# A change to a kernel

A Trainium2 kernel in raw Bass. Each change is traced through the code before it is run; then its result is given, and at the end why.

## The inputs

From the reference program:

~~~python
kernel_name = 'mk_xattn_ffn_d1_seqx_r4_3669d0'
~~~

The reference program's inputs, by name, type and shape:

~~~text
x: float32 [2, 512, 1024]
ctx_4096: float32 [2, 1024, 1024]
L0_xattn_x1_scale: float32 [1]
L0_xattn_x1_zp: float32 [1]
L0_xattn_x2_scale: float32 [1]
L0_xattn_x2_zp: float32 [1]
L0_ffn_W_base: float32 [1024, 1024]
L0_ffn_b_base: float32 [1024]
L0_ffn_W_router: float32 [8, 1024]
L0_ffn_A_stack: float32 [8, 16, 1024]
L0_ffn_B_stack: float32 [8, 1024, 16]
~~~

## The kernel

This version passes the check below. Parts that the changes do not touch are left out, as marked.

~~~python
from contextlib import ExitStack
import concourse.bass as bass
from concourse import mybir
P = 128
ALU = mybir.AluOpType
ACT = mybir.ActivationFunctionType
AX = mybir.AxisListType
F32 = mybir.dt.float32
F32R = mybir.dt.float32r
F16 = mybir.dt.float16
BF16 = mybir.dt.bfloat16
U8 = mybir.dt.uint8
I32 = mybir.dt.int32
U32 = mybir.dt.uint32
OFFSET = 1024.0
OFFSET_PAIR = 0x64006400
MIDDLE = 128.0
EPS = 1e-5
Y_SCALE = 1024.0
W_TOP = 16384.0
FLOOR = 1e-30
EXPONENT = 0x7F800000
RSQRT_SEED = float(0x5F3759DF)
SCALING = 2.0
def xattn_ffn(nc, x, ctx_kv, quant, w_t, bias, ar_t, b_t, out):
    B, S, D = x.shape
    T = B * S // P
    K = D // P
    ER = b_t.shape[0]
    EX = 8
    RANK = ER // EX
    AR = ar_t.shape[1] // K
    H = 512
# ... lines 34 to 39 stand in the diff
    x_tiles = x.rearrange("b (t p) d -> (b t) p d", p=P)
    out_tiles = out.rearrange("b (t p) d -> (b t) p d", p=P)
    ctx_tiles = ctx_kv.rearrange("b (k p) n -> (b k) p n", p=P)
    w_tiles = w_t.rearrange("(k p) n -> k p n", p=P)
    with ExitStack() as stack:
        def sb(name, shape, dt):
            return stack.enter_context(nc.sbuf_tensor(name, shape, dt))
        def sem(name):
            return stack.enter_context(nc.semaphore(name))
        xs = sb("xs", [P, T, D], F32)
        stage = sb("stage", [P, RING, D], F32)
        a2 = sb("a2", [P, N, D], F16)
        a1 = sb("a1", [P, T, D], F16)
        a1_t = sb("a1_t", [P, 4, K, P], F16)
        corr = sb("corr", [P, B, D], F32)
        bias_sb = sb("bias_sb", [P, D], F32)
        b_raw = sb("b_raw", [P, D], F32)
        w_hi = sb("w_hi", [P, K, D], F16)
        w_lo = sb("w_lo", [P, K, D], F16)
        ar_raw = sb("ar_raw", [P, K, AR], F32)
# ... lines 60 to 66 left out
        junk = sb("junk", [P, 2, D], BF16)
        hc = sb("hc", [P, ER], F32)
        hct_hi = sb("hct_hi", [P, P], F32R)
        hct_lo = sb("hct_lo", [P, P], F32R)
        ident = sb("ident", [P, P], F32)
        ident16 = sb("ident16", [P, P], F16)
        ones16 = sb("ones16", [P, 3 * P], F16)
        ones_b = sb("ones_b", [P, P], BF16)
        diag = sb("diag", [P, 3, P], BF16)
        expert_i = sb("expert_i", [P, EX], I32)
        expert = sb("expert", [P, EX], F32)
# ... lines 78 to 82 left out
        mvy = sb("mvy", [P, T, 2], F32)
        mvx = sb("mvx", [P, T, 2], F32)
        bnx = sb("bnx", [P, T, 2, 6], F32)
# ... lines 86 to 95 stand in the diff
        rowsum = sb("rowsum", [P, T], F32)
        row_term = sb("row_term", [P, T], F32)
        y_scale = sb("y_scale", [P, T], F32)
        y_bias = sb("y_bias", [P, T], F32)
# ... lines 100 to 104 left out
        c2 = sb("c2", [P, EX], F32)
        cw = sb("cw", [P, EX], F32)
        ps = stack.enter_context(nc.psum_tensor("ps", [P, 8, H], F32))
# ... lines 108 to 127 stand in the diff
        stage_in = [sem(f"stage_in{r}") for r in range(RING)]
        ar_in, b_in, bias_in = sem("ar_in"), sem("b_in"), sem("bias_in")
        stored = sem("stored")
        ident_ready, iota_ready, ident16_ready, ones_ready = (sem(n) for n in ("ident_ready", "iota_ready",
                                                                              "ident16_ready", "ones_ready"))
        a1_filled, a1_rest_filled, a2_first_filled, a2_filled = sem("a1_filled"), sem("a1_rest_filled"), sem("a2_first_filled"), sem("a2_filled")
        consts_ready = sem("consts_ready")
        vec_step = sem("vec_step")
        x_scaled, x_measured, x_quantised = (sem(n) for n in ("x_scaled", "x_measured", "x_quantised"))
# ... lines 137 to 148 stand in the diff
        y_scaled, y_ready, y_transposed = sem("y_scaled"), sem("y_ready"), sem("y_transposed")
        first_half_hi, first_half_lo = sem("first_half_hi"), sem("first_half_lo")
        yt_hi_ready, yt_lo_ready = sem("yt_hi_ready"), sem("yt_lo_ready")
        ar_done = sem("ar_done")
# ... lines 153 to 195 stand in the diff
            for i, (start, end) in enumerate(LAST_PIECES):
                sp.wait_ge(out_summed, T + i)
                sp.dma_start(out_tiles[T - 1][:, start:end], xs[:, T - 1, start:end]).then_inc(stored, 16)
            sp.wait_ge(stored, 16 * (T - 1 + len(LAST_PIECES)))
        @block.gpsimd
        def _(pool):
# ... lines 202 to 204 left out
            def then(ins):
                steps[0] += 1
                ins.then_inc(pool_step, 1)
                pool.wait_ge(pool_step, steps[0])
# ... lines 209 to 217 left out
            def scale_x(first, last):
                w = slice(first, last)
                pool.wait_ge(x_measured, last)
                inverse = inverse_roots(mvx, w)
                then(nc.gpsimd.tensor_scalar(q_scale[:, w], inverse, inv_s[:, 0:1], None, ALU.mult))
# ... lines 223 to 236 stand in the diff
                                    base=0, pattern=[[-1, P]], channel_multiplier=1).then_inc(ident_ready, 1)
            then(nc.gpsimd.memset(minus_half[:, :], -0.5))
            fill(a2[:, 4:8, :]).then_inc(a2_filled, 1)
            nc.gpsimd.iota(expert_i[:, :], pattern=[[1, EX]], base=0, channel_multiplier=0).then_inc(iota_ready, 1)
            fill(a1[:, 4:8, :]).then_inc(a1_rest_filled, 1)
            fill(a2[:, 8:16, :]).then_inc(a2_filled, 1)
# ... lines 243 to 253 stand in the diff
                if n < 4:
# ... lines 255 to 261 stand in the diff
                act.wait_ge(colsum_done, b + 1)
                nc.scalar.activation(corr[:, b, :].rearrange("p (h n) -> p h n", h=NH),
                                     ps[:, COLSUM_BANK:COLSUM_BANK + NH, :], ACT.Identity,
                                     bias=col_bias, scale=col_scale).then_inc(corr_ready, 1)
            def sum_row(t):
                act.wait_ge(x_quantised, t + 1)
                act.wait_ge(peaks_act, PEAKS)
                if t >= 2:
                    act.wait_ge(rows_summed, t - 1)
                nc.scalar.activation(junk[:, t % 2, :], a1[:, t, :], ACT.Copy, bias=-OFFSET - MIDDLE,
                                     accum_out=rowsum[:, t:t + 1]).then_inc(rows_summed, 1)
            def peaks_ar():
                act.wait_ge(ar_in, 16)
                nc.scalar.activation(junk[:, 0, :].rearrange("p (k c) -> p k c", k=K), ar_raw[:, :, 0:ER], ACT.Abs,
# ... lines 276 to 294 stand in the diff
                act.wait_ge(b_in, 16)
# ... lines 296 to 303 stand in the diff
                act.wait_ge(y_transposed, 1)
                for h, ready in ((0, first_half_hi), (1, yt_hi_ready)):
                    nc.scalar.activation(yt_hi[:, 0, h * K // 2:(h + 1) * K // 2, :].rearrange("p k c -> p (k c)"),
                                         ps[:, YT_BANKS.start + h, :], ACT.Copy).then_inc(ready, 1)
            def split_yt(t):
                act.wait_ge(y_transposed, t + 1)
                nc.scalar.activation(yt_hi[:, t % 2, :, :].rearrange("p (h k) c -> p h (k c)", h=2),
                                     ps[:, YT_BANKS, :], ACT.Copy).then_inc(yt_hi_ready, 1)
            def gate_weight(t):
                act.wait_ge(gate_diff, t + 1)
# ... lines 314 to 362 stand in the diff
        @block.vector
        def _(dve):
            steps = [0]
            def then(ins):
# ... lines 367 to 377 stand in the diff
            def statistics_x(t):
                dve.wait_ge(x0_half if t == 0 else x_in[t], 16)
                nc.vector.bn_stats(bnx[:, t, 0, :], xs[:, t, 0:H])
                dve.wait_ge(x_in[t], 16)
                then(nc.vector.bn_stats(bnx[:, t, 1, :], xs[:, t, H:D]))
                nc.vector.bn_aggr(mvx[:, t, :], bnx[:, t, :, :].rearrange("p a b -> p (a b)")).then_inc(x_measured, 1)
# ... lines 384 to 402 left out
            def quantise_x(t):
                if t == 4:
                    dve.wait_ge(a1_rest_filled, 1)
                dve.wait_ge(x_scaled, t + 1)
                nc.vector.tensor_scalar(low_bytes(a1[:, t, :]), xs[:, t, :], q_scale[:, t:t + 1],
                                        q_bias[:, t:t + 1], ALU.mult, ALU.add).then_inc(x_quantised, 1)
            def take_a1t(t):
                dve.wait_ge(a1_transposed, t + 1)
                if t >= 4:
                    dve.wait_ge(stage1_done, t - 3)
                nc.vector.tensor_scalar(a1_t[:, t % 4, :, :].rearrange("p k c -> p (k c)"),
                                        ps[:, a1_bank(t), :].bitcast(F16), minus_centre, None,
                                        ALU.add).then_inc(a1t_ready, 1)
            def sum_x1(t):
                dve.wait_ge(stage1_done, t + 1)
                dve.wait_ge(x_quantised, t + 1)
                nc.vector.scalar_tensor_tensor(
                    out=xs[:, t, :].rearrange("p (h n) -> p h n", h=NH),
# ... lines 421 to 465 stand in the diff
                                               in1=w_hi[:, k, :], op0=ALU.mult,
                                               op1=ALU.subtract).then_inc(w_lo_ready, 1)
            def split_b():
                dve.wait_ge(b_hi_ready, 1)
                nc.vector.tensor_tensor(b_lo[:, :], b_raw[:, :], b_hi[:, :].bitcast(F32),
                                        ALU.subtract).then_inc(b_lo_ready, 1)
            def split_first_yt():
                for h, hi_ready, lo_ready in ((0, first_half_hi, first_half_lo), (1, yt_hi_ready, yt_lo_ready)):
                    part = (slice(None), 0, slice(h * K // 2, (h + 1) * K // 2))
                    dve.wait_ge(hi_ready, 1)
                    nc.vector.tensor_tensor(yt_lo[part].rearrange("p k c -> p (k c)"), ps[:, YT_BANKS.start + h, :],
                                            yt_hi[part].rearrange("p k c -> p (k c)"),
                                            ALU.subtract).then_inc(lo_ready, 1)
            def split_yt(t):
                def halves(a):
                    return a.rearrange("p (h k) c -> p h (k c)", h=2)
                dve.wait_ge(yt_hi_ready, t + 1)
# ... lines 483 to 489 stand in the diff
                                        ALU.subtract).then_inc(gate_diff, 1)
                then(nc.vector.max_index(top_i[:, :], top[:, :], logits))
# ... lines 492 to 494 left out
                then(nc.vector.reciprocal(gate[:, 3:4], gate[:, 2:3]))
                nc.vector.tensor_scalar(c1[:, :], expert[:, :], top_f[:, 0:1], gate[:, 3:4], ALU.is_equal, ALU.mult)
                then(nc.vector.tensor_scalar(gate[:, 4:5], gate[:, 1:2], gate[:, 3:4], None, ALU.mult))
# ... lines 498 to 519 stand in the diff
                nc.vector.scalar_tensor_tensor(
                    out=xs[:, t, :].rearrange("p (h n) -> p h n", n=H),
                    in0=ps[:, OUT_BANK[t % 2]:OUT_BANK[t % 2] + NH, :], scalar=w_undo,
                    in1=xs[:, t, :].rearrange("p (h n) -> p h n", n=H),
# ... lines 524 to 531 stand in the diff
            nc.vector.reciprocal(inv_s[:, 0:1], prm[:, 0:1])
            nc.vector.reciprocal(inv_s[:, 2:3], prm[:, 2:3]).then_inc(consts_ready, 1)
# ... lines 534 to 540 left out
            nc.vector.tensor_scalar(row_shift, centre_1, MIDDLE, -float(D), ALU.subtract, ALU.mult)
            then(nc.vector.tensor_scalar(row_scale, z2c, s12, -1.0, ALU.mult, ALU.mult))
# ... lines 543 to 550 stand in the diff
            statistics_x(1)
            take_a1t(0)
            statistics_x(2)
# ... lines 554 to 616 stand in the diff
                dve.wait_ge(out_done, T + start // H)
                nc.vector.scalar_tensor_tensor(
                    out=xs[:, last, start:end],
                    in0=ps[:, OUT_BANK[1] + start // H, start % H:start % H + end - start],
                    scalar=w_undo, in1=xs[:, last, start:end],
# ... lines 622 to 631 stand in the diff
                last.then_inc(a1_transposed, 1)
            def column_sums(b, k):
                pe.wait_ge(ctx_ready, b * K + k + 1)
                for h in range(NH):
                    last = nc.tensor.matmul(ps[:, COLSUM_BANK + h, :], ones16[:, 0:P],
                                            a2[:, b * K + k, h * H:(h + 1) * H], start=k == 0, stop=k == K - 1)
                if k == K - 1:
                    last.then_inc(colsum_done, 1)
            def product(t, k):
                n = t // TB * K + k
                pe.wait_ge(ctx_ready, n + 1)
                for h in range(NH):
                    last = nc.tensor.matmul(ps[:, s1_bank(t) + h, :], a1_t[:, t % 4, k, :],
# ... lines 645 to 650 stand in the diff
                for k in range(K):
                    last = nc.tensor.transpose(ps[:, bank + k // 4, (k % 4) * P:(k % 4 + 1) * P],
                                               y[:, k * P:(k + 1) * P], ident[:, :])
# ... lines 654 to 662 stand in the diff
                    nc.tensor.matmul(dst, yt_hi[:, p, k, :], ar_lo[:, k, :], start=False, stop=False)
                    last = nc.tensor.matmul(dst, yt_lo[:, p, k, :], ar_hi[:, k, :], start=False, stop=k == K - 1)
                last.then_inc(ar_done, 1)
            def lora(t, halves=range(NH), stop=False):
                pe.wait_ge(hct_lo_ready, t + 1)
                for part, rhs in ((hct_hi, b_hi), (hct_hi, b_lo), (hct_lo, b_hi)):
                    for h in halves:
                        ins = nc.tensor.matmul(ps[:, OUT_BANK[t % 2] + h, :], part[:, :], rhs[:, h * H:(h + 1) * H],
# ... lines 671 to 748 stand in the diff
            last = T - 1
            pe.wait_ge(yt_lo_ready, T)
            narrow(last)
            pe.wait_ge(out_summed, last - 1)
# ... lines 753 to 758 left out
def kernel(x, ctx_4096, L0_xattn_x1_scale, L0_xattn_x1_zp, L0_xattn_x2_scale, L0_xattn_x2_zp,
# ... lines 760 to 763 left out
    D = x.shape[-1]
    experts, rank, _ = L0_ffn_A_stack.shape
# ... lines 766 to 783 left out
~~~

## The check

Each version is built for the chip and then run in the instruction-level simulator with its race detector on. The run must end, and the outputs must be finite and agree with the reference within bounds. A version can fail by a data race, a semaphore race, a deadlock, NaN or inf, wrong values, a read of memory that it has not written, or a refusal by the build. The simulator fills memory that was never written with NaN and refuses most reads of bytes that still belong to an earlier tile. The race detector takes semaphore waits and drains, with what follows from them, as order. Queue order serves between TensorE's matmuls and transposes, except in the row-tile case below; on another engine it does not order a compute instruction's write after an earlier compute instruction's read, whatever the distance. It also counts as data races, when nothing orders them, two engines on one PSUM bank and 32-partition quadrant, reads included; two matmuls from different row tiles of one tiling mode into one bank and quadrant; and two Pool instructions in which different Q7 cores both read or both write the same 16 partitions, the cores being counted from each operand's start partition. A wait on an engine's compute instruction covers its earlier compute instructions. Most reads of SBUF or PSUM bytes last written under another tensor's name are refused, padding included.

## Change 1, to the kernel above

~~~diff
--- before.py
+++ after.py
@@ -34,6 +34,7 @@
     NH = D // H
     N = B * K
     WARM_UP = 24
+    KEEP_WARM = (2, 5, 3)
     RING = 8
     TB = T // B
     assert ER == P and AR == ER + EX and NH == 2 and K == RING and T == 8 and B == 2
@@ -86,10 +87,11 @@
         rsx = sb("rsx", [P, 5, T], F32)
         minus_half = sb("minus_half", [P, T], F32)
         root = sb("root", [P, 3, T], F32)
-        peak = sb("peak", [P, 2 + K], F32)
+        peak = sb("peak", [P, 2 + K // 2], F32)
         top_w = sb("top_w", [P, 1], F32)
         power = sb("power", [P, 3], F32)
         scale = sb("scale", [P, 3], F32)
+        root_scale = sb("root_scale", [P, 3], F32)
         ar_undo = sb("ar_undo", [P, 1], F32)
         q_scale = sb("q_scale", [P, T], F32)
         q_bias = sb("q_bias", [P, T], F32)
@@ -108,20 +110,20 @@
         (s12, d1, z2c, col_scale, col_bias, row_scale, row_shift, centre_1, minus_centre, den_scale,
          w_undo, ratio) = (con[:, i:i + 1] for i in range(12))
         def s1_bank(t):
-            return 2 * (t % 2)
+            return 2 * (t % 2) if t < TB else 6
         def a1_bank(t):
-            return 4 + t % 2
+            return 4 + t % 2 if t < TB else 3
         def low_bytes(tile):
             return tile.bitcast(U8)[:, 0:2 * D:2]
+        def ar_bank(t):
+            return 3 if t == 1 else 2
         COLSUM_BANK = 6
-        PEAK_BANK = 6
-        PEAK_W_BANK = 4
+        WARM_BANK = 5
+        PEAK_BANK = 4
         YT_BANKS = slice(6, 8)
-        OUT_BANK = [0, 4]
-        AR_BANK = 2
-        HCT = slice(256, 256 + P)
+        OUT_BANK = [4, 0]
         LAST_PIECES = ((0, H), (H, H + H // 2), (H + H // 2, D))
-        PEAKS = 2 + K
+        PEAKS = 2 + K // 2
         quant_in = sem("quant_in")
         x0_half = sem("x0_half")
         x_in = [sem(f"x_in{t}") for t in range(T)]
@@ -137,12 +139,11 @@
         a1_transposed, a1t_ready = sem("a1_transposed"), sem("a1t_ready")
         ctx_ready = sem("ctx_ready")
         stage1_done, x1_summed = sem("stage1_done"), sem("x1_summed")
-        colsum_done, corr_ready, x1_ready = sem("colsum_done"), sem("corr_ready"), sem("x1_ready")
+        colsum_done, corr_ready = sem("colsum_done"), sem("corr_ready")
+        x1_ready, x1_pool_ready = sem("x1_ready"), sem("x1_pool_ready")
         rows_summed = sem("rows_summed")
-        ar_diag_ready, ar_peaks_done = sem("ar_diag_ready"), sem("ar_peaks_done")
-        ar_scale_ready, ar_hi_ready, ar_lo_ready = sem("ar_scale_ready"), sem("ar_hi_ready"), sem("ar_lo_ready")
-        peaks_act = sem("peaks_act")
-        w_diag_ready, w_peaks_done, w_scale_ready = sem("w_diag_ready"), sem("w_peaks_done"), sem("w_scale_ready")
+        peaks_act, diag_ready, peaks_done = sem("peaks_act"), sem("diag_ready"), sem("peaks_done")
+        scale_ready, ar_hi_ready, ar_lo_ready = sem("scale_ready"), sem("ar_hi_ready"), sem("ar_lo_ready")
         w_hi_ready, w_lo_ready = sem("w_hi_ready"), sem("w_lo_ready")
         b_hi_ready, b_lo_ready = sem("b_hi_ready"), sem("b_lo_ready")
         y_measured, pool_step = sem("y_measured"), sem("pool_step")
@@ -153,43 +154,45 @@
         gate_diff, gate_exp, hc_ready = sem("gate_diff"), sem("gate_exp"), sem("hc_ready")
         hc_transposed, hct_hi_ready, hct_lo_ready = sem("hc_transposed"), sem("hct_hi_ready"), sem("hct_lo_ready")
         out_done, bias_added, out_summed = sem("out_done"), sem("bias_added"), sem("out_summed")
-        def staged(n):
-            return stage_in[n % RING], 16 * (n // RING + 1)
+        def ctx_staged(n):
+            return stage_in[n % RING], 16 if n < K else 48
+        def w_staged(k):
+            return stage_in[k], 32
         block = stack.enter_context(nc.Block())
         @block.sync
         def _(sp):
             def load_x(t):
                 sp.dma_start(xs[:, t, :], x_tiles[t]).then_inc(x_in[t], 16)
-            def load_staged(n):
-                if n >= RING:
-                    sp.wait_ge(ctx_ready, n - RING + 1)
-                src = ctx_tiles[n] if n < N else w_tiles[n - N]
-                sp.dma_start(stage[:, n % RING, :], src).then_inc(stage_in[n % RING], 16)
+            def load_ctx(n):
+                if n >= K:
+                    sp.wait_ge(w_lo_ready, n - K + 1)
+                sp.dma_start(stage[:, n % RING, :], ctx_tiles[n]).then_inc(stage_in[n % RING], 16)
+            def load_w(k):
+                sp.wait_ge(ctx_ready, k + 1)
+                sp.dma_start(stage[:, k, :], w_tiles[k]).then_inc(stage_in[k], 16)
             sp.dma_start(xs[:, 0, 0:H], x_tiles[0][:, 0:H]).then_inc(x0_half, 16)
             sp.dma_start(xs[:, 0, H:D], x_tiles[0][:, H:D]).then_inc(x_in[0], 16)
             for n in range(3):
-                load_staged(n)
+                load_ctx(n)
             load_x(1)
-            load_staged(3)
-            load_staged(4)
+            load_ctx(3)
+            load_ctx(4)
             load_x(2)
-            load_staged(5)
-            load_staged(6)
+            load_ctx(5)
+            load_ctx(6)
             load_x(3)
-            load_staged(7)
+            load_ctx(7)
+            sp.dma_start(ar_raw[:, :, :].rearrange("p k c -> p (k c)"), ar_t).then_inc(ar_in, 16)
+            for k in range(K):
+                load_w(k)
             load_x(4)
+            sp.dma_start(b_raw[:, :], b_t).then_inc(b_in, 16)
+            sp.dma_start(bias_sb[:, :], bias.partition_broadcast(P)).then_inc(bias_in, 16)
             load_x(5)
-            for n in range(8, 12):
-                load_staged(n)
             load_x(6)
             load_x(7)
-            for n in range(12, N):
-                load_staged(n)
-            sp.dma_start(ar_raw[:, :, :].rearrange("p k c -> p (k c)"), ar_t).then_inc(ar_in, 16)
-            for n in range(N, N + K):
-                load_staged(n)
-            sp.dma_start(b_raw[:, :], b_t).then_inc(b_in, 16)
-            sp.dma_start(bias_sb[:, :], bias.partition_broadcast(P)).then_inc(bias_in, 16)
+            for n in range(K, N):
+                load_ctx(n)
             for t in range(T - 1):
                 sp.wait_ge(out_summed, t + 1)
                 sp.dma_start(out_tiles[t], xs[:, t, :]).then_inc(stored, 16)
@@ -223,14 +226,32 @@
                 then(nc.gpsimd.tensor_tensor(root[:, 2, w], mvx[:, w, 0], q_scale[:, w], ALU.mult))
                 nc.gpsimd.tensor_scalar(q_bias[:, w], root[:, 2, w], -1.0, prm[:, 1:2], ALU.mult,
                                         ALU.add).then_inc(x_scaled, last - first)
-            def scale_y(first, last):
-                w = slice(first, last)
-                pool.wait_ge(y_measured, last)
+            def scale_y(t):
+                w = slice(t, t + 1)
+                pool.wait_ge(y_measured, t + 1)
                 inverse = inverse_roots(mvy, w)
                 then(nc.gpsimd.tensor_scalar(y_scale[:, w], inverse, Y_SCALE, None, ALU.mult))
                 then(nc.gpsimd.tensor_tensor(root[:, 2, w], mvy[:, w, 0], y_scale[:, w], ALU.mult))
-                nc.gpsimd.tensor_scalar(y_bias[:, w], root[:, 2, w], -1.0, None,
-                                        ALU.mult).then_inc(y_scaled, last - first)
+                nc.gpsimd.tensor_scalar(y_bias[:, w], root[:, 2, w], -1.0, None, ALU.mult).then_inc(y_scaled, 1)
+            def make_y(t):
+                pool.wait_ge(y_scaled, t + 1)
+                if t > 0:
+                    pool.wait_ge(y_transposed, t)
+                nc.gpsimd.tensor_scalar(y[:, :], xs[:, t, :], y_scale[:, t:t + 1], y_bias[:, t:t + 1], ALU.mult,
+                                        ALU.add).then_inc(y_ready, 1)
+            def add_corr(t):
+                pool.wait_ge(x1_summed, t + 1)
+                pool.wait_ge(corr_ready, t // TB + 1)
+                nc.gpsimd.tensor_tensor(xs[:, t, :], xs[:, t, :], corr[:, t // TB, :],
+                                        ALU.add).then_inc(x1_pool_ready, 1)
+            def add_bias(t):
+                pool.wait_ge(rows_summed, t + 1)
+                then(nc.gpsimd.tensor_scalar(row_term[:, t:t + 1], rowsum[:, t:t + 1], row_shift, row_scale,
+                                             ALU.add, ALU.mult))
+                pool.wait_ge(y_ready, t + 1)
+                pool.wait_ge(bias_in, 16)
+                then(nc.gpsimd.tensor_scalar(xs[:, t, :], xs[:, t, :], 1.0, row_term[:, t:t + 1], ALU.mult, ALU.add))
+                nc.gpsimd.tensor_tensor(xs[:, t, :], xs[:, t, :], bias_sb[:, :], ALU.add).then_inc(bias_added, 1)
             nc.gpsimd.memset(ident[:, :], 0.0).then_inc(ident_ready, 1)
             pool.wait_ge(ident_ready, 1)
             nc.gpsimd.affine_select(out=ident[:, :], in_=ident[:, :], compare_op=ALU.not_equal, fill=1.0,
@@ -243,11 +264,25 @@
             pool.wait_ge(consts_ready, 1)
             scale_x(1, 2)
             scale_x(2, 4)
-            scale_x(4, 6)
-            scale_x(6, 8)
-            scale_y(0, 2)
+            scale_y(0)
+            make_y(0)
+            scale_y(1)
+            make_y(1)
+            add_corr(2)
+            add_corr(3)
+            scale_y(2)
+            add_bias(0)
+            scale_x(4, 5)
+            scale_y(3)
+            add_bias(1)
             for t in range(2, T):
-                scale_y(t, t + 1)
+                if 3 <= t < T - 1:
+                    scale_y(t + 1)
+                add_bias(t)
+                if t + 3 < T:
+                    scale_x(t + 3, t + 4)
+                if t + 2 < T:
+                    add_corr(t + 2)
         @block.scalar
         def _(act):
             def quantise_ctx(n):
@@ -255,7 +290,7 @@
                     act.wait_ge(a2_first_filled, n // 2 + 1)
                 elif n in (4, 8):
                     act.wait_ge(a2_filled, n // 4)
-                act.wait_ge(*staged(n))
+                act.wait_ge(*ctx_staged(n))
                 nc.scalar.activation(low_bytes(a2[:, n, :]), stage[:, n % RING, :], ACT.Identity,
                                      bias=prm[:, 3:4], scale=inv_s[:, 2:3]).then_inc(ctx_ready, 1)
             def make_corr(b):
@@ -276,19 +311,19 @@
                                      accum_out=peak[:, 0:1]).then_inc(peaks_act, 1)
                 nc.scalar.activation(junk[:, 1, 0:K * EX].rearrange("p (k c) -> p k c", k=K), ar_raw[:, :, ER:AR],
                                      ACT.Abs, accum_out=peak[:, 1:2]).then_inc(peaks_act, 1)
-            def peak_w(k):
-                act.wait_ge(*staged(N + k))
-                act.wait_ge(peaks_act, k + 1)
-                nc.scalar.activation(junk[:, k % 2, :], stage[:, k, :], ACT.Abs,
-                                     accum_out=peak[:, 2 + k:3 + k]).then_inc(peaks_act, 1)
+            def peak_of_two_w(i):
+                act.wait_ge(*w_staged(2 * i))
+                act.wait_ge(*w_staged(2 * i + 1))
+                act.wait_ge(peaks_act, i + 2)
+                nc.scalar.activation(junk[:, :, :], stage[:, 2 * i:2 * i + 2, :], ACT.Abs,
+                                     accum_out=peak[:, 2 + i:3 + i]).then_inc(peaks_act, 1)
             def split_ar():
-                act.wait_ge(ar_scale_ready, 1)
+                act.wait_ge(scale_ready, 1)
                 for cols, i in ((slice(0, ER), 0), (slice(ER, AR), 1)):
                     nc.scalar.activation(ar_hi[:, :, cols], ar_raw[:, :, cols], ACT.Identity,
                                          scale=scale[:, i:i + 1]).then_inc(ar_hi_ready, 1)
             def split_w(k):
-                act.wait_ge(*staged(N + k))
-                act.wait_ge(w_scale_ready, 1)
+                act.wait_ge(scale_ready, 1)
                 nc.scalar.activation(w_hi[:, k, :], stage[:, k, :], ACT.Identity,
                                      scale=scale[:, 2:3]).then_inc(w_hi_ready, 1)
             def split_b():
@@ -296,8 +331,7 @@
                 nc.scalar.activation(b_hi[:, :], b_raw[:, :], ACT.Copy).then_inc(b_hi_ready, 1)
             def make_y(t):
                 act.wait_ge(y_scaled, t + 1)
-                if t > 0:
-                    act.wait_ge(y_transposed, t)
+                act.wait_ge(y_transposed, t)
                 nc.scalar.activation(y[:, :], xs[:, t, :], ACT.Identity, bias=y_bias[:, t:t + 1],
                                      scale=y_scale[:, t:t + 1]).then_inc(y_ready, 1)
             def split_first_yt():
@@ -314,49 +348,43 @@
                 nc.scalar.activation(gate[:, 1:2], gate[:, 0:1], ACT.Exp, scale=ar_undo[:, 0:1]).then_inc(gate_exp, 1)
             def split_hct(t):
                 act.wait_ge(hc_transposed, t + 1)
-                nc.scalar.activation(hct_hi[:, :], ps[:, AR_BANK, HCT], ACT.Copy).then_inc(hct_hi_ready, 1)
+                nc.scalar.activation(hct_hi[:, :], ps[:, ar_bank(t), 0:P], ACT.Copy).then_inc(hct_hi_ready, 1)
             act.dma_start(prm[:, :], quant.partition_broadcast(P)).then_inc(quant_in, 16)
             act.wait_ge(ones_ready, 1)
             nc.scalar.activation(gate[:, 0:1], ones16[:, 0:1], ACT.Copy)
             act.wait_ge(quant_in, 16)
             act.wait_ge(consts_ready, 1)
-            for n in range(8):
+            for n in range(K):
                 quantise_ctx(n)
+            peaks_ar()
             act.wait_ge(consts_ready, 2)
             make_corr(0)
-            for n in range(8, N):
+            for i in range(K // 2):
+                peak_of_two_w(i)
+            split_first_yt()
+            for k in range(K):
+                split_w(k)
+            split_yt(1)
+            split_ar()
+            split_b()
+            for n in range(K, K + 6):
                 quantise_ctx(n)
-            peaks_ar()
-            for k in range(4):
-                peak_w(k)
+            gate_weight(0)
+            for n in range(K + 6, N):
+                quantise_ctx(n)
+            split_hct(0)
+            make_y(2)
+            gate_weight(1)
+            sum_row(0)
+            split_yt(2)
+            split_hct(1)
             make_corr(1)
-            peak_w(4)
-            make_y(0)
-            for k in range(5, K):
-                peak_w(k)
-            split_ar()
-            split_first_yt()
-            split_w(0)
-            split_w(1)
-            split_w(2)
-            make_y(1)
-            split_w(3)
-            split_w(4)
-            split_w(5)
-            gate_weight(0)
-            split_w(6)
-            split_w(7)
-            split_b()
-            split_yt(1)
-            split_hct(0)
-            sum_row(0)
             sum_row(1)
-            for t in range(1, T):
+            for t in range(2, T):
+                gate_weight(t)
                 if t + 1 < T:
                     make_y(t + 1)
-                gate_weight(t)
-                if t + 1 < T:
-                    sum_row(t + 1)
+                sum_row(t)
                 split_hct(t)
                 if t + 1 < T:
                     split_yt(t + 1)
@@ -367,11 +395,14 @@
                 steps[0] += 1
                 ins.then_inc(vec_step, 1)
                 dve.wait_ge(vec_step, steps[0])
+            def add_corr(t):
+                dve.wait_ge(x1_summed, t + 1)
+                dve.wait_ge(corr_ready, 1)
+                nc.vector.tensor_tensor(xs[:, t, :], xs[:, t, :], corr[:, 0, :], ALU.add).then_inc(x1_ready, 1)
+                dve.wait_ge(x1_ready, t + 1)
             def statistics_y(t):
-                dve.wait_ge(x1_summed, t + 1)
-                dve.wait_ge(corr_ready, t // TB + 1)
-                nc.vector.tensor_tensor(xs[:, t, :], xs[:, t, :], corr[:, t // TB, :], ALU.add).then_inc(x1_ready, 1)
-                dve.wait_ge(x1_ready, t + 1)
+                if t >= 2:
+                    dve.wait_ge(x1_pool_ready, t - 1)
                 nc.vector.bn_stats(bny[:, t, 0, :], xs[:, t, 0:H])
                 then(nc.vector.bn_stats(bny[:, t, 1, :], xs[:, t, H:D]))
                 nc.vector.bn_aggr(mvy[:, t, :], bny[:, t, :, :].rearrange("p a b -> p (a b)")).then_inc(y_measured, 1)
@@ -421,45 +452,30 @@
                     in0=ps[:, s1_bank(t):s1_bank(t) + 2, :], scalar=s12,
                     in1=xs[:, t, :].rearrange("p (h n) -> p h n", h=NH),
                     op0=ALU.mult, op1=ALU.add).then_inc(x1_summed, 1)
-            def spread(peaks, i):
-                return nc.vector.tensor_scalar(diag[:, i, :], ident16[:, :], peaks, None, ALU.mult)
-            def to_powers(first, last):
-                some = slice(first, last)
-                then(nc.vector.tensor_scalar(power[:, some], power[:, some], FLOOR, None, ALU.max))
-                then(nc.vector.tensor_scalar(power[:, some].bitcast(I32), power[:, some].bitcast(I32), EXPONENT, None,
+            def spread_peaks():
+                dve.wait_ge(peaks_act, PEAKS)
+                then(nc.vector.tensor_reduce(top_w[:, :], peak[:, 2:PEAKS], AX.X, ALU.max))
+                for i, peaks in enumerate((peak[:, 0:1], peak[:, 1:2], top_w[:, :])):
+                    nc.vector.tensor_scalar(diag[:, i, :], ident16[:, :], peaks, None, ALU.mult).then_inc(diag_ready, 1)
+            def make_scales():
+                dve.wait_ge(peaks_done, 1)
+                then(nc.vector.tensor_reduce(power[:, :], ps[:, PEAK_BANK, 0:3 * P].rearrange("p (g n) -> p g n", g=3),
+                                             AX.X, ALU.max))
+                then(nc.vector.tensor_scalar(power[:, :], power[:, :], FLOOR, None, ALU.max))
+                then(nc.vector.tensor_scalar(power[:, :].bitcast(I32), power[:, :].bitcast(I32), EXPONENT, None,
                                              ALU.bitwise_and))
-                then(nc.vector.reciprocal(scale[:, some], power[:, some]))
-            def peaks_ar():
-                dve.wait_ge(peaks_act, 2)
-                spread(peak[:, 0:1], 0)
-                spread(peak[:, 1:2], 1).then_inc(ar_diag_ready, 1)
-            def scale_ar():
-                dve.wait_ge(ar_peaks_done, 1)
-                then(nc.vector.tensor_reduce(power[:, 0:2], ps[:, PEAK_BANK, 0:2 * P].rearrange("p (g n) -> p g n", g=2),
-                                             AX.X, ALU.max))
-                to_powers(0, 2)
+                then(nc.vector.reciprocal(root_scale[:, :], power[:, :]))
+                nc.vector.tensor_scalar(scale[:, :], root_scale[:, :], W_TOP, None, ALU.mult).then_inc(scale_ready, 1)
                 nc.vector.tensor_scalar(ar_undo[:, :], power[:, 1:2], 1.0 / (W_TOP * Y_SCALE), None, ALU.mult)
-                then(nc.vector.tensor_scalar(ratio, scale[:, 0:1], 1.0 / SCALING, None, ALU.mult))
-                nc.vector.tensor_scalar(scale[:, 0:2], scale[:, 0:2], W_TOP, None, ALU.mult).then_inc(ar_scale_ready, 1)
-                dve.wait_ge(ar_scale_ready, 1)
+                then(nc.vector.tensor_scalar(ratio, root_scale[:, 0:1], 1.0 / SCALING, None, ALU.mult))
+                nc.vector.tensor_scalar(w_undo, power[:, 2:3], 1.0 / (W_TOP * Y_SCALE), None, ALU.mult)
+                then(nc.vector.tensor_scalar(den_scale, power[:, 2:3], ratio, None, ALU.mult))
             def split_ar():
                 dve.wait_ge(ar_hi_ready, 2)
                 for cols, i in ((slice(0, ER), 0), (slice(ER, AR), 1)):
                     nc.vector.scalar_tensor_tensor(out=ar_lo[:, :, cols], in0=ar_raw[:, :, cols],
                                                    scalar=scale[:, i:i + 1], in1=ar_hi[:, :, cols],
                                                    op0=ALU.mult, op1=ALU.subtract).then_inc(ar_lo_ready, 1)
-            def peaks_w():
-                dve.wait_ge(peaks_act, PEAKS)
-                then(nc.vector.tensor_reduce(top_w[:, :], peak[:, 2:2 + K], AX.X, ALU.max))
-                spread(top_w[:, :], 2).then_inc(w_diag_ready, 1)
-            def scale_w():
-                dve.wait_ge(w_peaks_done, 1)
-                then(nc.vector.tensor_reduce(power[:, 2:3], ps[:, PEAK_W_BANK, 0:P], AX.X, ALU.max))
-                to_powers(2, 3)
-                nc.vector.tensor_scalar(w_undo, power[:, 2:3], 1.0 / (W_TOP * Y_SCALE), None, ALU.mult)
-                nc.vector.tensor_scalar(den_scale, power[:, 2:3], ratio, None, ALU.mult)
-                nc.vector.tensor_scalar(scale[:, 2:3], scale[:, 2:3], W_TOP, None, ALU.mult).then_inc(w_scale_ready, 1)
-                dve.wait_ge(w_scale_ready, 1)
             def split_w(k):
                 dve.wait_ge(w_hi_ready, k + 1)
                 nc.vector.scalar_tensor_tensor(out=w_lo[:, k, :], in0=stage[:, k, :], scalar=scale[:, 2:3],
@@ -483,7 +499,7 @@
                 nc.vector.tensor_tensor(halves(yt_lo[:, t % 2, :, :]), ps[:, YT_BANKS, :],
                                         halves(yt_hi[:, t % 2, :, :]), ALU.subtract).then_inc(yt_lo_ready, 1)
             def gate_tile(t):
-                logits = ps[:, AR_BANK, ER:AR]
+                logits = ps[:, ar_bank(t), ER:AR]
                 dve.wait_ge(ar_done, t + 1)
                 then(nc.vector.max(top[:, :], logits))
                 nc.vector.tensor_scalar(gate[:, 0:1], top[:, 1:2], top[:, 0:1], None,
@@ -498,22 +514,16 @@
                 then(nc.vector.tensor_scalar(c2[:, :], expert[:, :], top_f[:, 1:2], gate[:, 4:5],
                                              ALU.is_equal, ALU.mult))
                 then(nc.vector.tensor_tensor(cw[:, :], c1[:, :], c2[:, :], ALU.add))
+                if t > 0:
+                    dve.wait_ge(hc_transposed, t)
                 nc.vector.tensor_tensor(hc[:, :].rearrange("p (e r) -> p e r", e=EX),
-                                        ps[:, AR_BANK, 0:ER].rearrange("p (e r) -> p e r", e=EX),
+                                        ps[:, ar_bank(t), 0:ER].rearrange("p (e r) -> p e r", e=EX),
                                         cw[:, :].unsqueeze(2).to_broadcast([P, EX, RANK]),
                                         ALU.mult).then_inc(hc_ready, 1)
             def split_hct(t):
                 dve.wait_ge(hct_hi_ready, t + 1)
-                nc.vector.tensor_tensor(hct_lo[:, :], ps[:, AR_BANK, HCT], hct_hi[:, :].bitcast(F32),
+                nc.vector.tensor_tensor(hct_lo[:, :], ps[:, ar_bank(t), 0:P], hct_hi[:, :].bitcast(F32),
                                         ALU.subtract).then_inc(hct_lo_ready, 1)
-            def add_bias(t):
-                dve.wait_ge(rows_summed, t + 1)
-                then(nc.vector.tensor_scalar(row_term[:, t:t + 1], rowsum[:, t:t + 1], row_shift, row_scale,
-                                             ALU.add, ALU.mult))
-                dve.wait_ge(y_ready, t + 1)
-                dve.wait_ge(bias_in, 16)
-                nc.vector.scalar_tensor_tensor(out=xs[:, t, :], in0=xs[:, t, :], scalar=row_term[:, t:t + 1],
-                                               in1=bias_sb[:, :], op0=ALU.add, op1=ALU.add).then_inc(bias_added, 1)
             def sum_out(t):
                 dve.wait_ge(out_done, t + 1)
                 dve.wait_ge(bias_added, t + 1)
@@ -524,8 +534,11 @@
                     op0=ALU.mult, op1=ALU.add).then_inc(out_summed, 1)
             nc.vector.memset(ones16[:, :], 1.0).then_inc(ones_ready, 1)
             nc.vector.memset(ones_b[:, :], 1.0).then_inc(ones_ready, 1)
-            for tile, first, filled in ((a2, 0, a2_first_filled), (a1, 0, a1_filled), (a2, 2, a2_first_filled),
-                                        (a1, 2, a1_filled)):
+            nc.vector.memset(a2[:, 0:2, :].rearrange("p t d -> p (t d)").bitcast(U32),
+                             OFFSET_PAIR).then_inc(a2_first_filled, 1)
+            dve.wait_ge(ident_ready, 2)
+            nc.vector.tensor_copy(ident16[:, :], ident[:, :]).then_inc(ident16_ready, 1)
+            for tile, first, filled in ((a1, 0, a1_filled), (a2, 2, a2_first_filled), (a1, 2, a1_filled)):
                 nc.vector.memset(tile[:, first:first + 2, :].rearrange("p t d -> p (t d)").bitcast(U32),
                                  OFFSET_PAIR).then_inc(filled, 1)
             dve.wait_ge(quant_in, 16)
@@ -543,8 +556,6 @@
             then(nc.vector.tensor_scalar(col_scale, d1, s12, None, ALU.mult))
             nc.vector.tensor_scalar(col_bias, col_scale, z2c, -float(D), ALU.mult, ALU.mult).then_inc(consts_ready, 1)
             dve.wait_ge(a1_filled, 2)
-            dve.wait_ge(ident_ready, 2)
-            nc.vector.tensor_copy(ident16[:, :], ident[:, :]).then_inc(ident16_ready, 1)
             statistics_x(0)
             scale_first_x()
             quantise_x(0)
@@ -554,63 +565,56 @@
             quantise_x(1)
             statistics_x(3)
             take_a1t(1)
+            dve.wait_ge(iota_ready, 1)
+            nc.vector.tensor_copy(expert[:, :], expert_i[:, :])
             sum_x1(0)
             quantise_x(2)
             take_a1t(2)
+            add_corr(0)
+            statistics_y(0)
             quantise_x(3)
-            statistics_x(4)
-            statistics_x(5)
             sum_x1(1)
             take_a1t(3)
+            sum_x1(2)
+            spread_peaks()
+            make_scales()
+            split_first_yt()
+            add_corr(1)
+            statistics_y(1)
+            sum_x1(3)
+            for k in range(4):
+                split_w(k)
+            split_yt(1)
+            split_ar()
+            for k in range(4, K):
+                split_w(k)
+            statistics_y(2)
+            gate_tile(0)
+            split_b()
+            statistics_x(4)
+            split_hct(0)
+            statistics_y(3)
+            gate_tile(1)
             quantise_x(4)
-            quantise_x(5)
-            sum_x1(2)
-            take_a1t(4)
-            statistics_x(6)
-            statistics_x(7)
-            sum_x1(3)
-            statistics_y(0)
-            statistics_y(1)
-            quantise_x(6)
-            quantise_x(7)
-            take_a1t(5)
-            peaks_ar()
-            sum_x1(4)
-            take_a1t(6)
-            scale_ar()
-            sum_x1(5)
-            peaks_w()
-            scale_w()
-            take_a1t(7)
-            sum_x1(6)
-            split_first_yt()
-            split_w(0)
-            split_w(1)
-            sum_x1(7)
-            split_w(2)
-            split_ar()
-            split_w(3)
-            split_w(4)
-            dve.wait_ge(iota_ready, 1)
-            then(nc.vector.tensor_copy(expert[:, :], expert_i[:, :]))
-            gate_tile(0)
-            split_w(5)
-            statistics_y(2)
-            split_w(6)
-            split_w(7)
-            split_b()
-            split_yt(1)
-            split_hct(0)
-            add_bias(0)
-            for t in range(1, T):
+            split_yt(2)
+            split_hct(1)
+            sum_out(0)
+            for t in range(2, T):
                 gate_tile(t)
+                if t + 2 < T:
+                    take_a1t(t + 2)
                 sum_out(t - 1)
+                if t + 3 < T:
+                    statistics_x(t + 3)
+                if t + 2 < T:
+                    sum_x1(t + 2)
                 split_hct(t)
-                add_bias(t)
+                if t + 3 < T:
+                    quantise_x(t + 3)
+                if t + 1 < T:
+                    split_yt(t + 1)
                 if t + 2 < T:
                     statistics_y(t + 2)
-                if t + 1 < T:
-                    split_yt(t + 1)
             last = T - 1
             dve.wait_ge(bias_added, T)
             for start, end in LAST_PIECES:
@@ -622,10 +626,15 @@
                     op0=ALU.mult, op1=ALU.add).then_inc(out_summed, 1)
         @block.tensor
         def _(pe):
+            def keep_warm(n):
+                for _ in range(n):
+                    nc.tensor.matmul(ps[:, WARM_BANK, 0:3 * P], ones16[:, 0:P], ones16[:, :], start=True, stop=True)
             def transpose_a1(t):
                 pe.wait_ge(x_quantised, t + 1)
-                if t >= 2:
-                    pe.wait_ge(a1t_ready, t - 1)
+                if t == TB:
+                    pe.wait_ge(x1_summed, TB)
+                elif t >= 2:
+                    pe.wait_ge(a1t_ready, t - 1 if t < TB else t)
                 bank = ps[:, a1_bank(t), :].bitcast(F16)
                 for k in range(K):
                     last = nc.tensor.transpose(bank[:, k * P:(k + 1) * P], a1[:, t, k * P:(k + 1) * P], ident16[:, :])
@@ -645,6 +654,11 @@
                                             a2[:, n, h * H:(h + 1) * H], start=k == 0, stop=k == K - 1)
                 if k == K - 1:
                     last.then_inc(stage1_done, 1)
+            def late_product(t):
+                pe.wait_ge(a1t_ready, t + 1)
+                pe.wait_ge(corr_ready, 2)
+                for k in range(K):
+                    product(t, k)
             def transpose_y(t):
                 pe.wait_ge(y_ready, t + 1)
                 bank = YT_BANKS.start
@@ -654,9 +668,9 @@
                 last.then_inc(y_transposed, 1)
             def transpose_hc(t):
                 pe.wait_ge(hc_ready, t + 1)
-                nc.tensor.transpose(ps[:, AR_BANK, HCT], hc[:, :], ident[:, :]).then_inc(hc_transposed, 1)
+                nc.tensor.transpose(ps[:, ar_bank(t), 0:P], hc[:, :], ident[:, :]).then_inc(hc_transposed, 1)
             def narrow(t):
-                dst = ps[:, AR_BANK, 0:AR]
+                dst = ps[:, ar_bank(t), 0:AR]
                 p = t % 2
                 for k in range(K):
                     nc.tensor.matmul(dst, yt_hi[:, p, k, :], ar_hi[:, k, :], start=k == 0, stop=False)
@@ -671,78 +685,91 @@
                                                start=False, stop=stop and part is hct_lo)
                 if stop:
                     ins.then_inc(out_done, 1)
-            def wide(t, k, stop, halves=range(NH)):
+            def wide(t, k, stop, halves=range(NH), parts=(0, 1, 2)):
                 p = t % 2
                 hi, lo = yt_hi[:, p, k, :], yt_lo[:, p, k, :]
-                for part, rhs in ((hi, w_hi), (hi, w_lo), (lo, w_hi)):
+                every = ((hi, w_hi), (hi, w_lo), (lo, w_hi))
+                for i in parts:
+                    part, rhs = every[i]
                     for h in halves:
                         ins = nc.tensor.matmul(ps[:, OUT_BANK[p] + h, :], part, rhs[:, k, h * H:(h + 1) * H],
-                                               start=k == 0 and part is hi and rhs is w_hi, stop=stop and part is lo)
+                                               start=k == 0 and i == 0, stop=stop and i == 2)
                 if stop:
                     ins.then_inc(out_done, 1)
             pe.wait_ge(ones_ready, 2)
             for _ in range(WARM_UP):
                 nc.tensor.matmul(ps[:, COLSUM_BANK, 0:3 * P], ones16[:, 0:P], ones16[:, :], start=True, stop=True)
             column_sums(0, 0)
+            keep_warm(KEEP_WARM[0])
             column_sums(0, 1)
+            keep_warm(KEEP_WARM[1])
             pe.wait_ge(ident16_ready, 1)
             transpose_a1(0)
             column_sums(0, 2)
-            for t in range(T):
+            keep_warm(KEEP_WARM[2])
+            for t in range(TB):
                 pe.wait_ge(a1t_ready, t + 1)
                 if t >= 2:
                     pe.wait_ge(x1_summed, t - 1)
                 for k in range(K):
-                    if t == T - 2 and k == 6:
-                        pe.wait_ge(w_diag_ready, 1)
-                        nc.tensor.matmul(ps[:, PEAK_W_BANK, 0:P], ones_b[:, :], diag[:, 2, :],
-                                         start=True, stop=True).then_inc(w_peaks_done, 1)
+                    if t == TB - 1 and k == 3:
+                        pe.wait_ge(diag_ready, 3)
+                        nc.tensor.matmul(ps[:, PEAK_BANK, 0:3 * P], ones_b[:, :],
+                                         diag[:, :, :].rearrange("p g n -> p (g n)"),
+                                         start=True, stop=True).then_inc(peaks_done, 1)
                     product(t, k)
                     if t == 0 and k >= 3:
                         column_sums(0, k)
-                    if t == TB:
-                        if k == 0:
-                            pe.wait_ge(corr_ready, 1)
-                        column_sums(1, k)
-                    if t == TB + 1 and k == 6:
-                        pe.wait_ge(corr_ready, 2)
-                        pe.wait_ge(ar_diag_ready, 1)
-                        nc.tensor.matmul(ps[:, PEAK_BANK, 0:2 * P], ones_b[:, :],
-                                         diag[:, 0:2, :].rearrange("p g n -> p (g n)"),
-                                         start=True, stop=True).then_inc(ar_peaks_done, 1)
-                    if t == T - 2 and k == 2:
-                        pe.wait_ge(ar_scale_ready, 1)
+                    if t + 1 < TB and k == 4:
+                        transpose_a1(t + 1)
+                    if t == TB - 1 and k == 4:
                         transpose_y(0)
-                    if t + 1 < T and k == (6 if t == 0 else 4):
-                        transpose_a1(t + 1)
-            pe.wait_ge(x1_summed, T - 1)
-            pe.wait_ge(first_half_lo, 1)
             for k in range(K):
+                pe.wait_ge(w_hi_ready, k + 1)
+                if k == 0:
+                    pe.wait_ge(first_half_lo, 1)
                 if k == K // 2:
                     pe.wait_ge(yt_lo_ready, 1)
+                wide(0, k, False, parts=(0, 2))
+            transpose_y(1)
+            pe.wait_ge(x1_summed, TB)
+            pe.wait_ge(yt_lo_ready, 2)
+            for k in range(K):
+                wide(1, k, False, parts=(0, 2))
+            pe.wait_ge(ar_lo_ready, 2)
+            narrow(0)
+            for k in range(K):
                 pe.wait_ge(w_lo_ready, k + 1)
-                wide(0, k, False)
-                if k == 3:
-                    pe.wait_ge(x1_summed, T)
-                    pe.wait_ge(yt_lo_ready, 1)
-                    pe.wait_ge(ar_lo_ready, 2)
-                    narrow(0)
+                wide(0, k, False, parts=(1,))
+            narrow(1)
+            transpose_hc(0)
+            for k in range(K):
+                wide(1, k, False, parts=(1,))
                 if k == 4:
-                    transpose_y(1)
+                    pe.wait_ge(b_lo_ready, 1)
+                    lora(0, stop=True)
                 if k == 6:
-                    transpose_hc(0)
-            pe.wait_ge(b_lo_ready, 1)
-            lora(0, stop=True)
-            for t in range(1, T - 1):
+                    transpose_y(2)
+            transpose_hc(1)
+            pe.wait_ge(yt_lo_ready, 3)
+            for k in range(K):
+                column_sums(1, k)
+            lora(1, stop=True)
+            for t in range(2, T - 1):
                 pe.wait_ge(yt_lo_ready, t + 1)
                 narrow(t)
-                if t >= 2:
-                    pe.wait_ge(out_summed, t - 1)
+                pe.wait_ge(out_summed, t - 1)
                 for k in range(K):
                     wide(t, k, k == K - 1)
-                    if k == 2:
+                    if k == 0 and t + 2 < T:
+                        transpose_a1(t + 2)
+                    if k == 2 and t + 2 < T:
+                        late_product(t + 2)
+                    if k == 3:
                         transpose_hc(t)
-                    if k == 3:
+                    if k == 4:
+                        if t + 2 < T:
+                            pe.wait_ge(x1_summed, t + 3)
                         transpose_y(t + 1)
                     if k == 5:
                         lora(t)
~~~

### Trace

1. Hunks in order.
- Constants: `KEEP_WARM`; `peak` has 6 columns, `PEAKS` = 6; new `root_scale`.
- Banks: `s1_bank` 0, 2, 0, 2, then 6; `a1_bank` 4, 5, 4, 5, then 3; `ar_bank` 2 (3 for t = 1); `WARM_BANK` 5; `PEAK_BANK` 4; `OUT_BANK` [4, 0]; the hc transpose goes to columns 0:P.
- Semaphores: new `x1_pool_ready`, `diag_ready`, `peaks_done`, `scale_ready`.
- SP: each `stage` slot holds ctx 0-7, then w, then ctx 8-15.
- Pool: gains `make_y`, `add_corr`, `add_bias`.
- ACT: `peak_of_two_w`, new order.
- DVE: `add_corr`, `spread_peaks`, `make_scales`, earlier `ident16` and `expert` copies, new order.
- PE: `keep_warm`, `late_product`, `wide` split into parts, new order.

2. Stage ring. Slot k counts 16 (ctx k), 32 (w k), 48 (ctx 8+k), matching `ctx_staged` and `w_staged`. `load_w(k)` waits `ctx_ready` k+1. `load_ctx(n)` waits `w_lo_ready` n-7, which follows ACT `split_w` through `w_hi_ready`. `split_w` drops its staged wait, but `peak_of_two_w` took both earlier on ACT.

3. `junk`. `peaks_ar` writes halves 0 and 1 (`peaks_act` 1, 2). Peak i waits i+2: 2 for i = 0, 5 for i = 3, reaching 6. `sum_row` waits `PEAKS`.

4. Early deadlock? `spread_peaks` needs 6 peaks, so `make_corr(0)` and `colsum_done` 1, given inside t = 0. PE at t = 3, k = 3 waits `diag_ready` 3; DVE first runs `sum_x1(2)`, needing only `stage1_done` 3. `transpose_y(0)` needs Pool `make_y(0)`, which needs `statistics_y(0)`, earlier on DVE. `scale_x(2, 4)` needs `x_measured` 4, given before `quantise_x(2)`. No cycle.

5. Bank 5. The last `keep_warm` precedes `transpose_a1(1)` on PE, and no other engine reads bank 5 before that transpose. `keep_warm` starts groups in bank 5 only, so the sums in 6-7 keep their bits.

6. Bank 4. The peak matmul waits `diag_ready` 3, whose DVE instructions follow `take_a1t(2)` and `take_a1t(3)`. `wide(0)` writes banks 4-5 after `w_hi_ready`, which follows `scale_ready`, which follows the reduce of bank 4. Closed by that chain.

7. `make_scales`. `scale` and `ar_undo` read data behind `then`. `ratio` carries a `then` before `den_scale` reads it, and that wait covers `ar_undo`; the last `then` covers `w_undo`. DVE reads `scale` later behind those waits. ACT reads `ar_undo` after `gate_diff`. `peak[:, 0:2]` is covered by `peaks_act` 6. The `expert` copy is followed by the `then` in `statistics_y(0)`.

8. Banks 6-7, first uses. `transpose_y(0)` overwrites the column sums. `y_ready` 1 follows `statistics_y(0)`, `add_corr(0)` and `corr_ready` 1. `transpose_y(1)` follows `yt_lo_ready` 1. `transpose_y(2)` follows `yt_lo_ready` 2. `column_sums(1)` follows `yt_lo_ready` 3. `late_product(4)` waits `corr_ready` 2. `transpose_y(t+1)` waits `x1_summed` t+3, the count after `sum_x1(t+2)`. `late_product(t+2)` follows `yt_lo_ready` t+1. For t = 6, `transpose_y(7)` follows `yt_lo_ready` 7. All ordered.

9. Banks 0-1 and 2-3. `wide(1)` and `narrow(0)` follow `x1_summed` 4. Groups are open in 4-5, 0-1, 2 and 3 at once. The Trainium skill, PSUM — Partial Sum Buffer, says a start clears bits in the output's bank only, so they do not disturb each other. `transpose_hc(0)` overwrites columns 0:128 after `hc_ready` 1, the last read of bank 2 in the gate. `narrow(2)` follows `lora(0)` and `lora(1)`, which wait `hct_lo_ready` 1 and 2. `transpose_a1(4)` writes bank 3 after `lora(1)`, so after both readers of bank 3; t = 5 waits `a1t_ready` 5.

10. Are `hct_hi` and `hct_lo` rewritten while `lora(0)` reads them? ACT `split_hct(1)` waits `hc_transposed` 2. PE issues `lora(0)` before `transpose_hc(1)`, and a wait covers earlier instructions. Likewise `lora(1)` precedes `transpose_hc(2)`. `hc` is guarded by the new `hc_transposed` t wait. `yt_hi` slot 0: `split_yt(2)` waits `y_transposed` 3, after every `wide(0)` and `narrow(0)`. Slot 1: `transpose_y(3)` follows all of `wide(1)`.

11. `gate` and `top` across tiles. `gate_tile(1)` writes `gate[:, 0:1]`, read by ACT `gate_weight(0)`. The `gate_exp` wait stands in left-out lines 492-494. `cw` is rewritten after the `then` on `max` of the next tile, which covers the earlier read.

12. `y_ready` now has two producers. Pool gives 1 and 2, ACT `make_y(2)` waits `y_transposed` 2, which follows `y_ready` 2. The increments are chained.

13. Pool on `xs`. `add_corr(2)` waits `x1_summed` 3; `add_corr(3)` uses `corr[:, 0]`; t ≥ 4 waits `corr_ready` 2. `statistics_y(t)` waits `x1_pool_ready` t-1: t = 2 gives 1, t = 7 gives 6. `add_bias(t)` waits `y_ready` t+1, covering the read by Pool or ACT. `row_shift` and `row_scale` precede `consts_ready` 2, which reaches Pool through `corr_ready`. All operands are in SBUF and start at partition 0. The `root` rewrites are covered provided `inverse_roots` opens with a `then`; its lines are left out.

14. Middle deadlock? `add_bias(0)` waits `rows_summed` 1. ACT before `sum_row(0)`: `gate_weight(1)` needs DVE `gate_tile(1)`, preceded by `statistics_y(3)` (Pool `add_corr(3)`, earlier) and `split_hct(0)`; `make_y(2)` needs `scale_y(2)`, earlier on Pool. `quantise_ctx(8..15)` needs `w_lo_ready` 1-8, given before `gate_tile(0)`. Then `scale_x(4, 5)` frees `quantise_x(4)`. `transpose_y(2)` needs `make_y(2)` only. `split_hct(1)`, `make_corr(1)`, `sum_row(1)` follow.

15. Loop t = 2. DVE `gate_tile(2)` needs `narrow(2)`, after `lora(1)`. `wide(2)` waits `out_summed` 1, from `sum_out(0)`. `take_a1t(4)` follows `transpose_a1(4)`. `sum_out(1)` needs `add_bias(1)`, after `scale_y(3)`. ACT `make_y(3)` waits `y_scaled` 4, `y_transposed` 3. Pool `add_bias(2)` needs `sum_row(2)`, after `make_y(3)`; then `scale_x(5, 6)` (`statistics_x(5)` done), `add_corr(4)`. `split_hct(2)` and `transpose_y(3)` follow `sum_x1(4)`. `statistics_y(4)` ends the trip.

16. Loop t = 3: Pool `scale_y(4)`, ACT `make_y(4)` (`y_transposed` 4 given in trip 2), `sum_row(3)`, `add_bias(3)`, `scale_x(6, 7)`. t = 5 runs `add_corr(7)`; t = 6 runs `scale_y(7)`. `sum_row(t)` for t ≥ 4 reads `a1` after `x_quantised`. Totals: `x_scaled` 8, `y_scaled` 8, `bias_added` 8. `out_done` counts 1, 2 from `lora`, then 3-7 from `wide`.

17. Tail. Tile 7 uses `OUT_BANK[1]` = 0 on both sides, after `out_summed` 6. `sum_out(6)` reads banks 4-5. `narrow(7)` follows `lora(6)`. The rest is in left-out lines 753-758.

18. Values. A two-row sum of magnitudes raises the w peak about twofold, which lowers the scale by a power of two; `w_undo` and `den_scale` use the same power.

19. Weighing. No printed line shows a race, a cycle or a count mismatch. The riskiest new access is `transpose_a1(4)` into bank 3 after the tile 1 gate, closed by `pe.wait_ge(hct_lo_ready, t + 1)` in `lora(1)`. The forecast is a pass, with the left-out helpers as remaining risk.

Verdict before the run: it passes the check (chance of passing: 66 in 100).

### Result

The version passed the check. It also gave the right result on a Trainium2 chip.

## Why change 1 passed

A near version failed with a data race:

~~~text
PsumBankConflict: PSUM bank conflict (core 0): DVE READ(ps) and the earlier PE WRITE(ps) both use PSUM bank 2, partitions 0-31, and nothing orders them: the earlier instruction is PE instruction #270 and engine DVE is only synchronized with PE instructions through #251.
Prior Instruction I-1509 :  PE Matmult out=[dt.float32@ps_set+1280:[[4096, 128], [1, 136]]] in=[dt.float16@ar_hi_set:[[1088, 128], [1, 136]], dt.float16@yt_lo_set+1024:[[2048, 128], [1, 128]]] start_tensor_calc=False stop_tensor_calc=False tile_size=(128, 128) tile_position=(0, 0) 
[cut]
~~~

From that version to this one (the hunks that bear on the fault; 2 others are left out):

~~~diff
--- before.py
+++ after.py
@@ -116,6 +116,6 @@
         def low_bytes(tile):
             return tile.bitcast(U8)[:, 0:2 * D:2]
-        def ar_cols(t, first, last):
-            return slice(2 * P * (t % 2) + first, 2 * P * (t % 2) + last)
+        def ar_bank(t):
+            return 3 if t == 1 else 2
         COLSUM_BANK = 6
         WARM_BANK = 5
@@ -501,5 +500,5 @@
                                         halves(yt_hi[:, t % 2, :, :]), ALU.subtract).then_inc(yt_lo_ready, 1)
             def gate_tile(t):
-                logits = ps[:, AR_BANK, ar_cols(t, ER, AR)]
+                logits = ps[:, ar_bank(t), ER:AR]
                 dve.wait_ge(ar_done, t + 1)
                 then(nc.vector.max(top[:, :], logits))
@@ -519,10 +518,10 @@
                     dve.wait_ge(hc_transposed, t)
                 nc.vector.tensor_tensor(hc[:, :].rearrange("p (e r) -> p e r", e=EX),
-                                        ps[:, AR_BANK, ar_cols(t, 0, ER)].rearrange("p (e r) -> p e r", e=EX),
+                                        ps[:, ar_bank(t), 0:ER].rearrange("p (e r) -> p e r", e=EX),
                                         cw[:, :].unsqueeze(2).to_broadcast([P, EX, RANK]),
                                         ALU.mult).then_inc(hc_ready, 1)
             def split_hct(t):
                 dve.wait_ge(hct_hi_ready, t + 1)
-                nc.vector.tensor_tensor(hct_lo[:, :], ps[:, AR_BANK, ar_cols(t, 0, P)], hct_hi[:, :].bitcast(F32),
+                nc.vector.tensor_tensor(hct_lo[:, :], ps[:, ar_bank(t), 0:P], hct_hi[:, :].bitcast(F32),
                                         ALU.subtract).then_inc(hct_lo_ready, 1)
             def sum_out(t):
@@ -670,7 +669,7 @@
             def transpose_hc(t):
                 pe.wait_ge(hc_ready, t + 1)
-                nc.tensor.transpose(ps[:, AR_BANK, ar_cols(t, 0, P)], hc[:, :], ident[:, :]).then_inc(hc_transposed, 1)
+                nc.tensor.transpose(ps[:, ar_bank(t), 0:P], hc[:, :], ident[:, :]).then_inc(hc_transposed, 1)
             def narrow(t):
-                dst = ps[:, AR_BANK, ar_cols(t, 0, AR)]
+                dst = ps[:, ar_bank(t), 0:AR]
                 p = t % 2
                 for k in range(K):
~~~

The weakest place is `narrow(1)`. PE issues it after `narrow(0)` and the `parts=(1,)` matmuls of tile 0, with no wait on `hc_ready` 1, while DVE `gate_tile(0)` waits on PE only for `ar_done` 1. In the earlier kernel `narrow(1)` came after `lora(0)` and its `hct_lo_ready` wait, so one bank served every tile. Here `return 3 if t == 1 else 2` keeps the write and the reads in different banks.

The near version put both tiles in bank 2 and separated them by columns through `ar_cols`. The message names a matmul at `ps_set+1280`, which is 2 × 512 + 256, with 136 columns and `yt_lo_set+1024`. That is the third matmul of `narrow(1)` at k = 0. Sixteen `wide` matmuls plus three lead from #251 to #270, so #251 is likely the end of `narrow(0)` and the DVE read is likely in `gate_tile(0)`.

The rule is in the message: two engines use one bank and partitions 0-31 with no order between them. The Trainium skill, PSUM — Partial Sum Buffer, agrees that disjoint columns of one bank and quadrant still collide. The near version on a chip: not run.

Bank 3 is free because `pe.wait_ge(x1_summed, TB)` precedes `narrow(1)`. It is reused by `transpose_a1(4)` only after `lora(1)` has waited `hct_lo_ready` 2.

The trace in hindsight. The trace closed the reuse of banks 2 and 3 but never set `narrow(1)` against the DVE reads of `gate_tile(0)`, the pair that `ar_bank` separates. Step 9 came closest, treating the split only as a matter of written-bits, and step 19 named a different access as riskiest.

Step 9 is false in "2 and 3 at once": `narrow(0)` ends its bank 2 group with `stop=k == K - 1` before `narrow(1)` starts, so at most the groups in 4-5, 0-1 and one of 2 and 3 are open together. The semaphore counts in steps 2, 3, 8, 13 and 16 recount correctly.

Steps 11, 13 and 17, and the `x_scaled` total in step 16, rested on left-out lines. The pass settles those for the check.

To carry over. When a PE schedule moves the next tile's matmuls ahead of the wait that covered the previous tile's PSUM readers, check which bank each one uses. Separate columns of one bank and quadrant do not keep two engines apart; a separate bank or a semaphore wait does.
